# A change to a kernel

A Trainium2 kernel in Tile for eight cores. Each change is traced through the code before it is run; then its result is given, and at the end why.

## The inputs

From the reference program:

~~~python
kernel_name = 'mk_prb_d1_jaxref_r8_ec6bf3'
_drawn_inputs = setup_float32
def setup_float32(seed: int=0):
    np.random.seed(seed)
    _w = jnp.asarray
    def _L0_attn_setup():
        import jax, jax.numpy as jnp
        import numpy as np
        import math
        EMB = 128
        HEADS = 16
        B, S = (2, 256)
        key = jax.random.key(0)
        k_x, k_wq, k_bq, k_wu, k_bu = jax.random.split(key, 5)
        lim = 1.0 / math.sqrt(EMB)
        x = jax.random.normal(k_x, (B, S, EMB), dtype=jnp.float32)
        wq = jax.random.uniform(k_wq, (EMB, EMB), jnp.float32, -lim, lim)
        bq = jax.random.uniform(k_bq, (EMB,), jnp.float32, -lim, lim)
        wu = jax.random.uniform(k_wu, (EMB, EMB), jnp.float32, -lim, lim)
        bu = jax.random.uniform(k_bu, (EMB,), jnp.float32, -lim, lim)
        return {'x': x, 'wq': wq, 'bq': bq, 'wu': wu, 'bu': bu}
    _L0_attn_in = _L0_attn_setup()
    def _L0_ffn_setup():
        import jax, jax.numpy as jnp
        import numpy as np
        D_IN, D_HID = (128, 512)
        def _ternary(key, shape):
            return jax.random.randint(key, shape, -1, 2).astype(jnp.float32)
        def _tlin(x, w, s):
            return jnp.einsum('bsi,oi->bso', x, w) * s
        key = jax.random.key(0)
        ks = jax.random.split(key, 12)
        inv = lambda fan: 1.0 / np.sqrt(fan).astype(np.float32)
        return {'x': jax.random.normal(ks[0], (4, 256, D_IN), dtype=jnp.float32), 'w1_w': _ternary(ks[1], (D_HID, D_IN)), 'w1_s': jax.random.uniform(ks[2], (D_HID,), dtype=jnp.float32) * inv(D_IN), 'w2_w': _ternary(ks[3], (D_HID, D_IN)), 'w2_s': jax.random.uniform(ks[4], (D_HID,), dtype=jnp.float32) * inv(D_IN), 'h1_w': _ternary(ks[5], (D_HID, D_HID)), 'h1_s': jax.random.uniform(ks[6], (D_HID,), dtype=jnp.float32) * inv(D_HID), 'h2_w': _ternary(ks[7], (D_HID, D_HID)), 'h2_s': jax.random.uniform(ks[8], (D_HID,), dtype=jnp.float32) * inv(D_HID), 'w3_w': _ternary(ks[9], (D_IN, D_HID)), 'w3_s': jax.random.uniform(ks[10], (D_IN,), dtype=jnp.float32) * inv(D_HID)}
    _L0_ffn_in = _L0_ffn_setup()
    _d = {'L0_attn_x': _L0_attn_in['x'], 'L0_attn_wq': _L0_attn_in['wq'], 'L0_attn_bq': _L0_attn_in['bq'], 'L0_attn_wu': _L0_attn_in['wu'], 'L0_attn_bu': _L0_attn_in['bu'], 'L0_ffn_w1_w': _L0_ffn_in['w1_w'], 'L0_ffn_w1_s': _L0_ffn_in['w1_s'], 'L0_ffn_w2_w': _L0_ffn_in['w2_w'], 'L0_ffn_w2_s': _L0_ffn_in['w2_s'], 'L0_ffn_h1_w': _L0_ffn_in['h1_w'], 'L0_ffn_h1_s': _L0_ffn_in['h1_s'], 'L0_ffn_h2_w': _L0_ffn_in['h2_w'], 'L0_ffn_h2_s': _L0_ffn_in['h2_s'], 'L0_ffn_w3_w': _L0_ffn_in['w3_w'], 'L0_ffn_w3_s': _L0_ffn_in['w3_s']}
    _x0 = _d['L0_attn_x']
    _d['L0_attn_x'] = jax.random.normal(jax.random.fold_in(jax.random.key(0), 1), (32, 256, 128), dtype=_x0.dtype)
    del _x0
    return _d
def setup_float32(seed=0):
    import zlib
    import numpy as np
    out = dict(_drawn_inputs(seed))
    spreads = {}
    factors = {}
    for name, (base, spread) in spreads.items():
        noise = np.random.default_rng([zlib.crc32(name.encode()), seed]).standard_normal(out[name].shape)
        drawn = base * np.exp(spread * noise) if base else spread * noise
        out[name] = jnp.asarray(drawn.astype(out[name].dtype))
    for name, factor in factors.items():
        out[name] = (out[name] * factor).astype(out[name].dtype)
    return out
def setup_inputs():
    return {k: jnp.asarray(v).astype(jnp.bfloat16) for k, v in setup_float32(0).items()}
~~~

## The kernel

This version passes the check below.

~~~python
from contextlib import ExitStack
from concourse import mybir
from concourse.masks import make_identity
F32 = mybir.dt.float32
BF = mybir.dt.bfloat16
AF = mybir.ActivationFunctionType
OP = mybir.AluOpType
AX = mybir.AxisListType
ET = mybir.EngineType
def input_shard_spec():
    return {"L0_attn_x": (("core_a", "core_b", "hbm"), None, None)}
def kernel(tc, ins, outs):
    with ExitStack() as st:
        _body(tc, ins, outs, st)
def _body(tc, ins, outs, st):
    nc = tc.nc
    out = outs[0]
    x_d = ins["L0_attn_x"]
    sb = st.enter_context(tc.sbuf_pool(name="sb", bufs=1))
    pp = st.enter_context(tc.sbuf_pool(name="pp", bufs=3))
    psS = st.enter_context(tc.psum_pool(name="psS", bufs=3))
    psM = st.enter_context(tc.psum_pool(name="psM", bufs=1))
    st.enter_context(tc.manual_schedule(engines={ET.PE, ET.Activation, ET.DVE, ET.SP}))
    def sbt(name, shape, dt=BF):
        return sb.tile(shape, dt, name=name)
    def big():
        return psS.tile([128, 2, 512], F32, name="S")
    M0 = psM.tile([128, 512], F32, name="M0")
    M1 = psM.tile([128, 512], F32, name="M1")
    slots = [M0[:, 0:256], M0[:, 256:512], M1[:, 256:512]]
    sidx = [0]
    def slot():
        sidx[0] += 1
        return slots[sidx[0] % 3]
    xs = sbt("xs", [128, 4, 2, 128])
    xv = x_d.rearrange("b (p a) e -> p b a e", a=2)
    nc.sync.dma_start(out=xs[:, 0:2], in_=xv[:, 0:2])
    nc.scalar.dma_start(out=xs[:, 2:4], in_=xv[:, 2:4])
    sv = sbt("sv", [128, 4, 4])
    for i, k in enumerate(["w1_s", "w2_s", "h1_s", "h2_s"]):
        nc.scalar.dma_start(out=sv[:, i, :], in_=ins["L0_ffn_" + k].rearrange("(p c) -> p c", c=4))
    zz = sbt("zz", [128, 512])
    nc.vector.memset(zz[:], 0.0)
    bq4 = sbt("bq4", [128, 16])
    nc.vector.memset(bq4[:], 0.0)
    eps = sbt("eps", [128, 1], F32)
    nc.vector.memset(eps[:], 1e-5)
    wqz = sbt("wqz", [128, 16, 32])
    nc.vector.memset(wqz[:], 0.0)
    w1n = sbt("w1n", [128, 4, 128])
    nc.sync.dma_start(out=w1n[:], in_=ins["L0_ffn_w1_w"].rearrange("(p c) i -> p c i", c=4))
    wqn = sbt("wqn", [128, 128])
    nc.sync.dma_start(out=wqn[:], in_=ins["L0_attn_wq"][:, :])
    w2n = sbt("w2n", [128, 4, 128])
    nc.sync.dma_start(out=w2n[:], in_=ins["L0_ffn_w2_w"].rearrange("(p c) i -> p c i", c=4))
    bqT = ins["L0_attn_bq"].rearrange("(j d) -> d j", d=8)
    for r in range(4):
        nc.sync.dma_start(out=bq4[32 * r:32 * r + 8, :], in_=bqT)
    h1n = sbt("h1n", [128, 4, 512])
    nc.sync.dma_start(out=h1n[:], in_=ins["L0_ffn_h1_w"].rearrange("(p c) i -> p c i", c=4))
    wun = sbt("wun", [128, 128])
    nc.sync.dma_start(out=wun[:], in_=ins["L0_attn_wu"][:, :])
    h2n = sbt("h2n", [128, 4, 512])
    nc.sync.dma_start(out=h2n[:], in_=ins["L0_ffn_h2_w"].rearrange("(p c) i -> p c i", c=4))
    w3n = sbt("w3n", [128, 512])
    nc.sync.dma_start(out=w3n[:], in_=ins["L0_ffn_w3_w"][:, :])
    ident = sbt("ident", [128, 128])
    make_identity(nc, ident[:])
    I32 = sbt("I32", [128, 4, 8])
    nc.gpsimd.tensor_copy(I32[:], ident[:].rearrange("p (x q) -> p x q", x=4)[:, :, 0:8])
    sf = sbt("sf", [128, 4, 4], F32)
    nc.gpsimd.tensor_copy(sf[:], sv[:])
    ws = [sbt("w1s", [128, 4, 128]), sbt("w2s", [128, 4, 128]), sbt("h1s", [128, 4, 512]), sbt("h2s", [128, 4, 512])]
    def wscale(i, src):
        for c in range(4):
            nc.gpsimd.tensor_scalar(out=ws[i][:, c, :], in0=src[:, c, :], scalar1=sf[:, i, c:c + 1], scalar2=None, op0=OP.mult)
    wscale(0, w1n)
    wscale(1, w2n)
    Vsb = sbt("Vsb", [128, 16, 2, 4, 9])
    nc.gpsimd.memset(Vsb[:, :, :, :, 8:9], 1.0)
    wscale(2, h1n)
    s3b = sbt("s3b", [128, 128])
    nc.gpsimd.dma_start(out=s3b[:], in_=ins["L0_ffn_w3_s"].rearrange("(o e) -> o e", o=1).to_broadcast([128, 128]))
    bub = sbt("bub", [128, 128])
    nc.gpsimd.dma_start(out=bub[:], in_=ins["L0_attn_bu"].rearrange("(o e) -> o e", o=1).to_broadcast([128, 128]))
    wscale(3, h2n)
    wur = sbt("wur", [128, 4, 4, 4, 8])
    wv = wun[:].rearrange("e (h b j d) -> e h j b d", h=2, b=4, j=2)
    for h in range(2):
        for jj in range(2):
            nc.gpsimd.tensor_copy(wur[:, 2 * h + jj], wv[:, h, jj].rearrange("e b (o d) -> e b o d", o=1).to_broadcast([128, 4, 4, 8]))
    resid = sbt("resid", [128, 8, 128], F32)
    nc.gpsimd.tensor_tensor(out=resid[:], in0=xs[:].rearrange("p b a e -> p (b a) e"),
                            in1=bub[:].rearrange("p (o e) -> p o e", o=1).to_broadcast([128, 8, 128]), op=OP.add)
    wt = big()
    def warm(n):
        for _ in range(n):
            nc.tensor.matmul(wt[:, 0, :], lhsT=zz[:, 0:128], rhs=zz[:], start=True, stop=True, skip_group_check=True)
    st6 = sbt("st6", [128, 8, 6], F32)
    mv = sbt("mv", [128, 8, 2], F32)
    sd = sbt("sd", [128, 8], F32)
    rstd = sbt("rstd", [128, 8], F32)
    nb = sbt("nb", [128, 8], F32)
    xn = sbt("xn", [128, 8, 128])
    xT = sbt("xT", [128, 1024])
    w12T = sbt("w12T", [128, 8, 128])
    def stats(i):
        nc.vector.bn_stats(out=st6[:, i, :], in_=xs[:, i // 2, i % 2, :])
    def aggr(hf):
        for i in range(4 * hf, 4 * hf + 4):
            nc.vector.bn_aggr(out=mv[:, i, :], in_=st6[:, i, :])
    def rs(hf):
        s4 = slice(4 * hf, 4 * hf + 4)
        nc.vector.reciprocal(out=rstd[:, s4], in_=sd[:, s4])
        nc.vector.scalar_tensor_tensor(out=nb[:, s4], in0=mv[:, s4, 0], scalar=-1.0, in1=rstd[:, s4], op0=OP.mult, op1=OP.mult)
    def sq(hf):
        s4 = slice(4 * hf, 4 * hf + 4)
        nc.scalar.activation(out=sd[:, s4], in_=mv[:, s4, 1], func=AF.Sqrt, bias=eps[:, 0:1])
    def nrm_v(i):
        nc.vector.tensor_scalar(out=xn[:, i, :], in0=xs[:, i // 2, i % 2, :], scalar1=mv[:, i, 0:1],
                                scalar2=rstd[:, i:i + 1], op0=OP.subtract, op1=OP.mult)
    def nrm_a(i):
        nc.scalar.activation(out=xn[:, i, :], in_=xs[:, i // 2, i % 2, :], func=AF.Identity, scale=rstd[:, i:i + 1], bias=nb[:, i:i + 1])
    def tr_mm(tv, srcs):
        for q, sr in enumerate(srcs):
            nc.tensor.transpose(tv[:, q * 128:q * 128 + 128], sr, ident[:])
    def bf(ap):
        return ap.bitcast(BF)
    xb = bf(M1[:])
    wb = bf(M0[:])
    warm(6)
    tr_mm(wb[:, 0:512], [ws[0][:, c, :] for c in range(4)])
    tr_mm(xb[:, 0:128], [wqn[:]])
    warm(2)
    tr_mm(wb[:, 512:1024], [ws[1][:, c, :] for c in range(4)])
    for i in range(4):
        stats(i)
    aggr(0)
    sq(0)
    stats(4)
    stats(5)
    nc.scalar.copy(wqz[:, :, 0:8], xb[:, 0:128].rearrange("p (j d) -> p j d", d=8))
    rs(0)
    nrm_v(0)
    nrm_v(1)
    nc.scalar.copy(w12T[:, 0:4].rearrange("p c o -> p (c o)"), wb[:, 0:512])
    nrm_a(2)
    nrm_a(3)
    stats(6)
    stats(7)
    aggr(1)
    sq(1)
    tr_mm(xb[:, 256:768], [xn[:, i, :] for i in range(4)])
    rs(1)
    nc.vector.tensor_copy(xT[:, 0:512], xb[:, 256:768])
    nrm_v(4)
    nrm_v(5)
    nrm_a(6)
    nrm_a(7)
    KX = sbt("KX", [128, 16, 16, 16])
    sil = sbt("sil", [128, 4, 1024])
    hT = sbt("hT", [128, 4, 1024])
    def q_piece(jq):
        ps = big()
        pv = ps[:].rearrange("k t (j y q) -> k (t j) y q", j=2, y=16)
        for jj in range(4):
            for r in range(4):
                nc.tensor.matmul(pv[32 * r:32 * r + 32, jj].rearrange("k y (a q) -> k y a q", a=2), lhsT=wqz[:, 4 * jq + jj, :],
                                 rhs=xT[:, 256 * r:256 * r + 256].rearrange("k (a y q) -> k y a q", a=2, y=16),
                                 start=True, stop=True, skip_group_check=True)
        nc.vector.tensor_tensor(out=KX[:, :, 4 * jq:4 * jq + 4].rearrange("k y j q -> k j y q"), in0=pv,
                                in1=bq4[:, 4 * jq:4 * jq + 4].rearrange("k (j o q) -> k j o q", o=1, q=1).to_broadcast([128, 4, 16, 16]), op=OP.add)
    ab = [M0, M1]
    def a_piece(u):
        hf, c = u // 4, u % 4
        ps = ab[u % 2]
        cs = slice(512 * hf, 512 * hf + 512)
        nc.tensor.matmul(ps[:], lhsT=w12T[:, c, :], rhs=xT[:, cs], start=True, stop=True, skip_group_check=True)
        nc.scalar.activation(out=sil[:, c, cs], in_=ps[:], func=AF.Silu)
    def b_piece(c, k):
        cs = slice(256 * k, 256 * k + 256)
        ps = slot()
        nc.tensor.matmul(ps, lhsT=w12T[:, 4 + c, :], rhs=xT[:, cs], start=True, stop=True, skip_group_check=True)
        nc.vector.tensor_tensor(out=hT[:, c, cs], in0=ps, in1=sil[:, c, cs], op=OP.mult)
    def v_piece(y4):
        ps = slot()
        for y in range(4):
            for h in range(2):
                o = (2 * y + h) * 32
                nc.tensor.matmul(ps[:, o:o + 32], lhsT=KX[:, y4 + y, 8 * h:8 * h + 8].rearrange("k j q -> k (j q)"),
                                 rhs=I32[:].rearrange("p x i -> p (x i)"), start=True, stop=True, skip_group_check=True)
        nc.vector.tensor_copy(Vsb[:, y4:y4 + 4, :, :, 0:8].rearrange("p y h x i -> p (y h x) i"),
                              ps.rearrange("p (k i) -> p k i", i=8))
    SC = 1.0 / (128.0 ** 0.5)
    On = sbt("On", [128, 16, 2, 4, 8])
    OT = sbt("OT", [128, 2, 4, 16, 8])
    rec = sbt("rec", [128, 16, 8], F32)
    pre = sbt("pre", [128, 4, 1024])
    g1 = sbt("g1", [128, 4, 1024])
    g2 = sbt("g2", [128, 4, 1024])
    Ps = {}
    def fill(y):
        Ss = [big(), big()]
        for h in range(2):
            for r in range(4):
                nc.tensor.matmul(Ss[r // 2][:, r % 2, 256 * h:256 * h + 256],
                                 lhsT=KX[32 * r:32 * r + 32, y, 8 * h:8 * h + 8].rearrange("k j q -> k (j q)"),
                                 rhs=KX[32 * r:32 * r + 32, y].rearrange("k j q -> k (j q)"), start=True, stop=True, skip_group_check=True)
        P = pp.tile([128, 4, 2, 256], BF, name="P")
        Ps[y] = (P, Ss)
    def expo(y, rp):
        P, Ss = Ps[y]
        nc.scalar.activation(out=P[:, 2 * rp:2 * rp + 2].rearrange("p r h q -> p (r h q)"), in_=Ss[rp][:].rearrange("p r q -> p (r q)"),
                             func=AF.Exp, scale=SC)
    def av(y, rp):
        P, _ = Ps[y]
        pov = M1[:, 0:216].rearrange("p (y h x i) -> p y h x i", y=3, h=2, x=4)
        for r in (2 * rp, 2 * rp + 1):
            for hq in range(2):
                for h in range(2):
                    nc.tensor.matmul(pov[:, y % 3, hq, r, :], lhsT=P[:, r, h, 128 * hq:128 * hq + 128], rhs=Vsb[:, y, h, r, :],
                                     start=h == 0, stop=h == 1, skip_group_check=True)
    def norm(y0, n):
        pk = M1[:, 0:72 * n].rearrange("p (k i) -> p k i", i=9)
        rk = rec[:, y0:y0 + n].rearrange("p y k -> p (y k)")
        nc.vector.reciprocal(out=rk, in_=pk[:, :, 8])
        nc.vector.tensor_tensor(out=On[:, y0:y0 + n].rearrange("p y h x d -> p (y h x) d"), in0=pk[:, :, 0:8],
                                in1=rk.rearrange("p (k o) -> p k o", o=1).to_broadcast([128, 8 * n, 8]), op=OP.mult)
        for hq in range(2):
            nc.vector.transpose(out=OT[:, hq, :, y0:y0 + n].rearrange("p k y q -> p y k q"),
                                in_=On[:, y0:y0 + n, hq].rearrange("p y x d -> p y (x d)"))
    def h1_piece(k, co):
        cs = slice(256 * k, 256 * k + 256)
        ps = slot()
        for ci in range(4):
            nc.tensor.matmul(ps, lhsT=h1T[:, 4 * co + ci, :], rhs=hT[:, ci, cs], start=ci == 0, stop=ci == 3, skip_group_check=True)
        nc.vector.tensor_copy(pre[:, co, cs], ps)
    h1T = sbt("h1T", [128, 16, 128])
    h2T = sbt("h2T", [128, 16, 128])
    w3T = sbt("w3T", [128, 4, 128])
    WUZ = sbt("WUZ", [128, 4, 4, 128])
    mx = sbt("mx", [128, 4], F32)
    def hw_tr(dst, src, co):
        tv = bf(slot())
        tr_mm(tv, [src[:, co, :].rearrange("p (q c) -> p c q", c=4)[:, ci, :] for ci in range(4)])
        nc.vector.tensor_copy(dst[:, 4 * co:4 * co + 4].rearrange("p c o -> p (c o)"), tv)
    def w3_tr():
        tv = bf(slot())
        tr_mm(tv, [w3n[:].rearrange("p (q c) -> p c q", c=4)[:, ci, :] for ci in range(4)])
        nc.vector.tensor_tensor(out=w3T[:], in0=tv.rearrange("p (c o) -> p c o", c=4),
                                in1=s3b[:].rearrange("p (c o) -> p c o", c=1).to_broadcast([128, 4, 128]), op=OP.mult)
    def wu_tr(k2):
        if k2 == 0:
            nc.vector.tensor_reduce(out=mx[:], in_=ident[:].rearrange("p (b x d) -> p x b d", b=4, x=4), axis=AX.XY, op=OP.add)
        ps = slot()
        for k in range(2):
            nc.tensor.matmul(ps[:, k * 128:k * 128 + 128], lhsT=wur[:, 2 * k2 + k].rearrange("e b x d -> e (b x d)"), rhs=ident[:],
                             start=True, stop=True, skip_group_check=True)
        for xq in range(4):
            nc.vector.tensor_scalar(out=WUZ[:, 2 * k2:2 * k2 + 2, xq, :], in0=ps.rearrange("p (k e) -> p k e", k=2), scalar1=mx[:, xq:xq + 1],
                                    scalar2=None, op0=OP.mult)
    a_piece_0 = M0
    tr_mm(xb[:, 0:512], [xn[:, i, :] for i in range(4, 8)])
    nc.scalar.copy(w12T[:, 4:8].rearrange("p c o -> p (c o)"), wb[:, 512:1024])
    nc.vector.tensor_copy(xT[:, 512:1024], xb[:, 0:512])
    a_piece(0)
    q_piece(0)
    a_piece(1)
    q_piece(1)
    a_piece(2)
    q_piece(2)
    a_piece(3)
    a_piece(4)
    q_piece(3)
    a_piece(5)
    a_piece(6)
    a_piece(7)
    v_piece(0)
    fill(0)
    for k in range(4):
        hw_tr(h1T, ws[2], k)
    for c in range(4):
        b_piece(c, 0)
    v_piece(4)
    L = lambda f, *a: (lambda: f(*a))
    jobs = {y: [] for y in range(16)}
    for n in range(16):
        jobs[min(n, 15)].append(L(h1_piece, n // 4, n % 4))
        if n < 12:
            jobs[n].append(L(b_piece, n % 4, 1 + n // 4))
    jobs[4].append(L(v_piece, 8))
    jobs[7].append(L(v_piece, 12))
    for k in range(4):
        jobs[6 + 2 * k].append(L(hw_tr, h2T, ws[3], k))
    jobs[13].append(w3_tr)
    jobs[14].append(L(wu_tr, 0))
    jobs[15].append(L(wu_tr, 1))
    for y in range(16):
        expo(y, 0)
        expo(y, 1)
        if y + 1 < 16:
            fill(y + 1)
        av(y, 0)
        js = jobs.get(y, [])
        half = (len(js) + 1) // 2
        for j in js[:half]:
            j()
        av(y, 1)
        for j in js[half:]:
            j()
        if y % 3 == 2 or y == 15:
            norm(y - y % 3, y % 3 + 1)
    Yt = big()
    yb = sbt("yb", [128, 4, 2, 128])
    evs = [sbt("ev%d" % k, [128, 8, 256]) for k in range(4)]
    with tc.collective(replica_groups=[list(range(8))], shared_outs=[e[:] for e in evs], sems=4) as cc:
        for k in range(4):
            cs = slice(256 * k, 256 * k + 256)
            nc.scalar.activation(out=g1[:, :, cs], in_=pre[:, :, cs], func=AF.Gelu)
        for a in range(2):
            for k in range(4):
                nc.tensor.matmul(Yt[:, a, :], lhsT=OT[:, k // 2, 2 * (k % 2) + a].rearrange("p y q -> p (y q)"),
                                 rhs=WUZ[:, k].rearrange("p x e -> p (x e)"), start=k == 0, stop=False, skip_group_check=True)
        Hs = {}
        def h2_mm(k):
            cs = slice(256 * k, 256 * k + 256)
            H = Hs[k] = big()
            for co in range(4):
                for ci in range(4):
                    nc.tensor.matmul(H[:, co // 2, 256 * (co % 2):256 * (co % 2) + 256], lhsT=h2T[:, 4 * co + ci, :], rhs=g1[:, ci, cs],
                                     start=ci == 0, stop=ci == 3, skip_group_check=True)
            nc.scalar.activation(out=g2[:, :, cs], in_=H[:].rearrange("p t (c q) -> p (t c) q", c=2), func=AF.Gelu)
        def fin(k):
            for a in range(2):
                for ci in range(4):
                    nc.tensor.matmul(Yt[:, a, 128 * k:128 * k + 128], lhsT=g2[:, ci, 256 * k + 128 * a:256 * k + 128 * a + 128],
                                     rhs=w3T[:, ci, :], start=False, stop=ci == 3, skip_group_check=True)
            nc.vector.tensor_tensor(out=yb[:, k], in0=Yt[:, :, 128 * k:128 * k + 128], in1=resid[:, 2 * k:2 * k + 2], op=OP.add)
            cc.remote_dma_broadcast_einops(evs[k][:], yb[:, k].rearrange("p a e -> p (a e)"), remote_sem=cc.sems[k], repeat="R p f -> S p R f")
        h2_mm(0)
        h2_mm(1)
        fin(0)
        h2_mm(2)
        fin(1)
        h2_mm(3)
        fin(2)
        fin(3)
        for k in range(4):
            cc.wait_inc(cc.sems[k], 16, acquire=[evs[k][:]])
    ov = out.rearrange("(R b) (p a) e -> p R b (a e)", R=8, a=2)
    for k in range(4):
        nc.sync.dma_start(out=ov[:, :, k, :], in_=evs[k][:])
~~~

## The check

Each version is built for the chip and then run in the instruction-level simulator with its race detector on. The run must end, and the outputs must be finite and agree with the reference within bounds. A version can fail by a data race, a semaphore race, a deadlock, NaN or inf, wrong values, a read of memory that it has not written, or a refusal by the build. The simulator fills memory that was never written with NaN and refuses most reads of bytes that still belong to an earlier tile. Tile gives a tile its slot at its first write; tiles of one tag take their slots in the order in which the code first writes them, while other ready work may be reordered; a deadlock over slots is found when the kernel is built.

## Change 1, to the kernel above

~~~diff
--- before.py
+++ after.py
@@ -19,19 +19,20 @@
     sb = st.enter_context(tc.sbuf_pool(name="sb", bufs=1))
     pp = st.enter_context(tc.sbuf_pool(name="pp", bufs=3))
     psS = st.enter_context(tc.psum_pool(name="psS", bufs=3))
-    psM = st.enter_context(tc.psum_pool(name="psM", bufs=1))
-    st.enter_context(tc.manual_schedule(engines={ET.PE, ET.Activation, ET.DVE, ET.SP}))
+    psM = st.enter_context(tc.psum_pool(name="psM", bufs=2))
+    st.enter_context(tc.manual_schedule(engines={ET.PE, ET.Activation, ET.DVE, ET.SP, ET.Pool}))
     def sbt(name, shape, dt=BF):
         return sb.tile(shape, dt, name=name)
     def big():
         return psS.tile([128, 2, 512], F32, name="S")
-    M0 = psM.tile([128, 512], F32, name="M0")
-    M1 = psM.tile([128, 512], F32, name="M1")
-    slots = [M0[:, 0:256], M0[:, 256:512], M1[:, 256:512]]
-    sidx = [0]
-    def slot():
-        sidx[0] += 1
-        return slots[sidx[0] % 3]
+    def bank():
+        return psM.tile([128, 512], F32, name="M")
+    cur = [None]
+    def slot(first=False):
+        if first:
+            cur[0] = bank()
+            return cur[0][:, 0:256]
+        return cur[0][:, 256:512]
     xs = sbt("xs", [128, 4, 2, 128])
     xv = x_d.rearrange("b (p a) e -> p b a e", a=2)
     nc.sync.dma_start(out=xs[:, 0:2], in_=xv[:, 0:2])
@@ -68,22 +69,17 @@
     make_identity(nc, ident[:])
     I32 = sbt("I32", [128, 4, 8])
     nc.gpsimd.tensor_copy(I32[:], ident[:].rearrange("p (x q) -> p x q", x=4)[:, :, 0:8])
-    sf = sbt("sf", [128, 4, 4], F32)
-    nc.gpsimd.tensor_copy(sf[:], sv[:])
-    ws = [sbt("w1s", [128, 4, 128]), sbt("w2s", [128, 4, 128]), sbt("h1s", [128, 4, 512]), sbt("h2s", [128, 4, 512])]
-    def wscale(i, src):
-        for c in range(4):
-            nc.gpsimd.tensor_scalar(out=ws[i][:, c, :], in0=src[:, c, :], scalar1=sf[:, i, c:c + 1], scalar2=None, op0=OP.mult)
-    wscale(0, w1n)
-    wscale(1, w2n)
     Vsb = sbt("Vsb", [128, 16, 2, 4, 9])
     nc.gpsimd.memset(Vsb[:, :, :, :, 8:9], 1.0)
-    wscale(2, h1n)
     s3b = sbt("s3b", [128, 128])
     nc.gpsimd.dma_start(out=s3b[:], in_=ins["L0_ffn_w3_s"].rearrange("(o e) -> o e", o=1).to_broadcast([128, 128]))
     bub = sbt("bub", [128, 128])
     nc.gpsimd.dma_start(out=bub[:], in_=ins["L0_attn_bu"].rearrange("(o e) -> o e", o=1).to_broadcast([128, 128]))
-    wscale(3, h2n)
+    sf = sbt("sf", [128, 4, 4], F32)
+    nc.gpsimd.tensor_copy(sf[:], sv[:])
+    h2s = sbt("h2s", [128, 4, 512])
+    for c in range(4):
+        nc.gpsimd.tensor_scalar(out=h2s[:, c, :], in0=h2n[:, c, :], scalar1=sf[:, 3, c:c + 1], scalar2=None, op0=OP.mult)
     wur = sbt("wur", [128, 4, 4, 4, 8])
     wv = wun[:].rearrange("e (h b j d) -> e h j b d", h=2, b=4, j=2)
     for h in range(2):
@@ -126,13 +122,14 @@
             nc.tensor.transpose(tv[:, q * 128:q * 128 + 128], sr, ident[:])
     def bf(ap):
         return ap.bitcast(BF)
-    xb = bf(M1[:])
-    wb = bf(M0[:])
+    xb = bf(wt[:, 1, :])
+    wb = bf(bank()[:])
+    xc = bf(bank()[:])
     warm(6)
-    tr_mm(wb[:, 0:512], [ws[0][:, c, :] for c in range(4)])
+    tr_mm(wb[:, 0:512], [w1n[:, c, :] for c in range(4)])
     tr_mm(xb[:, 0:128], [wqn[:]])
     warm(2)
-    tr_mm(wb[:, 512:1024], [ws[1][:, c, :] for c in range(4)])
+    tr_mm(wb[:, 512:1024], [w2n[:, c, :] for c in range(4)])
     for i in range(4):
         stats(i)
     aggr(0)
@@ -150,9 +147,9 @@
     stats(7)
     aggr(1)
     sq(1)
-    tr_mm(xb[:, 256:768], [xn[:, i, :] for i in range(4)])
+    tr_mm(xc[:, 0:512], [xn[:, i, :] for i in range(4)])
     rs(1)
-    nc.vector.tensor_copy(xT[:, 0:512], xb[:, 256:768])
+    nc.vector.tensor_copy(xT[:, 0:512], xc[:, 0:512])
     nrm_v(4)
     nrm_v(5)
     nrm_a(6)
@@ -160,30 +157,31 @@
     KX = sbt("KX", [128, 16, 16, 16])
     sil = sbt("sil", [128, 4, 1024])
     hT = sbt("hT", [128, 4, 1024])
-    def q_piece(jq):
-        ps = big()
-        pv = ps[:].rearrange("k t (j y q) -> k (t j) y q", j=2, y=16)
-        for jj in range(4):
+    def q_mm(pv, ph, j0, n):
+        for jj in range(n):
             for r in range(4):
-                nc.tensor.matmul(pv[32 * r:32 * r + 32, jj].rearrange("k y (a q) -> k y a q", a=2), lhsT=wqz[:, 4 * jq + jj, :],
-                                 rhs=xT[:, 256 * r:256 * r + 256].rearrange("k (a y q) -> k y a q", a=2, y=16),
+                nc.tensor.matmul(pv[32 * r:32 * r + 32, jj].rearrange("k y (a q) -> k y a q", a=2), lhsT=wqz[:, j0 + jj, :],
+                                 rhs=xT[:, 256 * r:256 * r + 256].rearrange("k (a y q) -> k y a q", a=2, y=16)[:, 8 * ph:8 * ph + 8],
                                  start=True, stop=True, skip_group_check=True)
-        nc.vector.tensor_tensor(out=KX[:, :, 4 * jq:4 * jq + 4].rearrange("k y j q -> k j y q"), in0=pv,
-                                in1=bq4[:, 4 * jq:4 * jq + 4].rearrange("k (j o q) -> k j o q", o=1, q=1).to_broadcast([128, 4, 16, 16]), op=OP.add)
-    ab = [M0, M1]
+        nc.vector.tensor_tensor(out=KX[:, 8 * ph:8 * ph + 8, j0:j0 + n].rearrange("k y j q -> k j y q"), in0=pv,
+                                in1=bq4[:, j0:j0 + n].rearrange("k (j o q) -> k j o q", o=1, q=1).to_broadcast([128, n, 8, 16]), op=OP.add)
+    def q_piece(jh):
+        q_mm(big()[:].rearrange("k t (j y q) -> k (t j) y q", j=4, y=8), 0, 8 * jh, 8)
+    def q_late(jq, first=False):
+        q_mm(bank()[:].rearrange("k (j y q) -> k j y q", j=4, y=8), 1, 4 * jq, 4)
     def a_piece(u):
         hf, c = u // 4, u % 4
-        ps = ab[u % 2]
+        ps = bank()
         cs = slice(512 * hf, 512 * hf + 512)
         nc.tensor.matmul(ps[:], lhsT=w12T[:, c, :], rhs=xT[:, cs], start=True, stop=True, skip_group_check=True)
-        nc.scalar.activation(out=sil[:, c, cs], in_=ps[:], func=AF.Silu)
-    def b_piece(c, k):
+        nc.scalar.activation(out=sil[:, c, cs], in_=ps[:], func=AF.Silu, scale=sf[:, 0, c:c + 1])
+    def b_piece(c, k, first=False):
         cs = slice(256 * k, 256 * k + 256)
-        ps = slot()
+        ps = slot(first)
         nc.tensor.matmul(ps, lhsT=w12T[:, 4 + c, :], rhs=xT[:, cs], start=True, stop=True, skip_group_check=True)
-        nc.vector.tensor_tensor(out=hT[:, c, cs], in0=ps, in1=sil[:, c, cs], op=OP.mult)
-    def v_piece(y4):
-        ps = slot()
+        nc.vector.scalar_tensor_tensor(out=hT[:, c, cs], in0=ps, scalar=sf[:, 1, c:c + 1], in1=sil[:, c, cs], op0=OP.mult, op1=OP.mult)
+    def v_piece(y4, first=False):
+        ps = slot(first)
         for y in range(4):
             for h in range(2):
                 o = (2 * y + h) * 32
@@ -212,16 +210,19 @@
         P, Ss = Ps[y]
         nc.scalar.activation(out=P[:, 2 * rp:2 * rp + 2].rearrange("p r h q -> p (r h q)"), in_=Ss[rp][:].rearrange("p r q -> p (r q)"),
                              func=AF.Exp, scale=SC)
-    def av(y, rp):
+    Oe = sbt("Oe", [128, 16, 72], F32)
+    def av(y):
         P, _ = Ps[y]
-        pov = M1[:, 0:216].rearrange("p (y h x i) -> p y h x i", y=3, h=2, x=4)
-        for r in (2 * rp, 2 * rp + 1):
+        cur[0] = bank()
+        pov = cur[0][:, 0:72].rearrange("p (h x i) -> p h x i", h=2, x=4)
+        for r in range(4):
             for hq in range(2):
                 for h in range(2):
-                    nc.tensor.matmul(pov[:, y % 3, hq, r, :], lhsT=P[:, r, h, 128 * hq:128 * hq + 128], rhs=Vsb[:, y, h, r, :],
+                    nc.tensor.matmul(pov[:, hq, r, :], lhsT=P[:, r, h, 128 * hq:128 * hq + 128], rhs=Vsb[:, y, h, r, :],
                                      start=h == 0, stop=h == 1, skip_group_check=True)
+        nc.vector.tensor_copy(Oe[:, y, :], cur[0][:, 0:72])
     def norm(y0, n):
-        pk = M1[:, 0:72 * n].rearrange("p (k i) -> p k i", i=9)
+        pk = Oe[:, y0:y0 + n].rearrange("p y (k i) -> p (y k) i", i=9)
         rk = rec[:, y0:y0 + n].rearrange("p y k -> p (y k)")
         nc.vector.reciprocal(out=rk, in_=pk[:, :, 8])
         nc.vector.tensor_tensor(out=On[:, y0:y0 + n].rearrange("p y h x d -> p (y h x) d"), in0=pk[:, :, 0:8],
@@ -229,87 +230,94 @@
         for hq in range(2):
             nc.vector.transpose(out=OT[:, hq, :, y0:y0 + n].rearrange("p k y q -> p y k q"),
                                 in_=On[:, y0:y0 + n, hq].rearrange("p y x d -> p y (x d)"))
-    def h1_piece(k, co):
+    def h1_piece(k, co, first=False):
         cs = slice(256 * k, 256 * k + 256)
-        ps = slot()
+        ps = slot(first)
         for ci in range(4):
             nc.tensor.matmul(ps, lhsT=h1T[:, 4 * co + ci, :], rhs=hT[:, ci, cs], start=ci == 0, stop=ci == 3, skip_group_check=True)
-        nc.vector.tensor_copy(pre[:, co, cs], ps)
+        nc.vector.tensor_scalar(out=pre[:, co, cs], in0=ps, scalar1=sf[:, 2, co:co + 1], scalar2=None, op0=OP.mult)
     h1T = sbt("h1T", [128, 16, 128])
     h2T = sbt("h2T", [128, 16, 128])
     w3T = sbt("w3T", [128, 4, 128])
     WUZ = sbt("WUZ", [128, 4, 4, 128])
     mx = sbt("mx", [128, 4], F32)
-    def hw_tr(dst, src, co):
-        tv = bf(slot())
+    def hw_tr(dst, src, co, first=False):
+        tv = bf(slot(first))
         tr_mm(tv, [src[:, co, :].rearrange("p (q c) -> p c q", c=4)[:, ci, :] for ci in range(4)])
         nc.vector.tensor_copy(dst[:, 4 * co:4 * co + 4].rearrange("p c o -> p (c o)"), tv)
-    def w3_tr():
-        tv = bf(slot())
+    def w3_tr(first=False):
+        tv = bf(slot(first))
         tr_mm(tv, [w3n[:].rearrange("p (q c) -> p c q", c=4)[:, ci, :] for ci in range(4)])
         nc.vector.tensor_tensor(out=w3T[:], in0=tv.rearrange("p (c o) -> p c o", c=4),
                                 in1=s3b[:].rearrange("p (c o) -> p c o", c=1).to_broadcast([128, 4, 128]), op=OP.mult)
-    def wu_tr(k2):
+    def wu_tr(k2, first=False):
         if k2 == 0:
             nc.vector.tensor_reduce(out=mx[:], in_=ident[:].rearrange("p (b x d) -> p x b d", b=4, x=4), axis=AX.XY, op=OP.add)
-        ps = slot()
+        ps = slot(first)
         for k in range(2):
             nc.tensor.matmul(ps[:, k * 128:k * 128 + 128], lhsT=wur[:, 2 * k2 + k].rearrange("e b x d -> e (b x d)"), rhs=ident[:],
                              start=True, stop=True, skip_group_check=True)
         for xq in range(4):
             nc.vector.tensor_scalar(out=WUZ[:, 2 * k2:2 * k2 + 2, xq, :], in0=ps.rearrange("p (k e) -> p k e", k=2), scalar1=mx[:, xq:xq + 1],
                                     scalar2=None, op0=OP.mult)
-    a_piece_0 = M0
-    tr_mm(xb[:, 0:512], [xn[:, i, :] for i in range(4, 8)])
+    xd = bf(bank()[:])
+    tr_mm(xd[:, 0:512], [xn[:, i, :] for i in range(4, 8)])
     nc.scalar.copy(w12T[:, 4:8].rearrange("p c o -> p (c o)"), wb[:, 512:1024])
-    nc.vector.tensor_copy(xT[:, 512:1024], xb[:, 0:512])
+    nc.vector.tensor_copy(xT[:, 512:1024], xd[:, 0:512])
     a_piece(0)
+    a_piece(1)
     q_piece(0)
-    a_piece(1)
+    a_piece(2)
     q_piece(1)
-    a_piece(2)
-    q_piece(2)
     a_piece(3)
     a_piece(4)
-    q_piece(3)
     a_piece(5)
+    fill(0)
     a_piece(6)
     a_piece(7)
-    v_piece(0)
-    fill(0)
+    v_piece(0, True)
+    hw_tr(h1T, h1n, 0)
+    hw_tr(h1T, h1n, 1, True)
+    hw_tr(h1T, h1n, 2)
+    hw_tr(h1T, h1n, 3, True)
+    b_piece(0, 0)
+    b_piece(1, 0, True)
+    b_piece(2, 0)
+    b_piece(3, 0, True)
+    v_piece(4)
+    L = lambda f, *a: (lambda first: f(*a, first))
+    jobs = {y: [] for y in range(17)}
+    for n in range(12):
+        jobs[n].append(L(b_piece, n % 4, 1 + n // 4))
+    jobs[12].append(w3_tr)
+    jobs[13].append(L(wu_tr, 0))
+    jobs[14].append(L(wu_tr, 1))
+    for n in range(16):
+        jobs[n].append(L(h1_piece, n // 4, n % 4))
+    jobs[5].append(L(v_piece, 8))
+    jobs[6].append(L(v_piece, 12))
     for k in range(4):
-        hw_tr(h1T, ws[2], k)
-    for c in range(4):
-        b_piece(c, 0)
-    v_piece(4)
-    L = lambda f, *a: (lambda: f(*a))
-    jobs = {y: [] for y in range(16)}
-    for n in range(16):
-        jobs[min(n, 15)].append(L(h1_piece, n // 4, n % 4))
-        if n < 12:
-            jobs[n].append(L(b_piece, n % 4, 1 + n // 4))
-    jobs[4].append(L(v_piece, 8))
-    jobs[7].append(L(v_piece, 12))
-    for k in range(4):
-        jobs[6 + 2 * k].append(L(hw_tr, h2T, ws[3], k))
-    jobs[13].append(w3_tr)
-    jobs[14].append(L(wu_tr, 0))
-    jobs[15].append(L(wu_tr, 1))
+        jobs[7 + 2 * k].append(L(hw_tr, h2T, h2s, k))
+    def run_jobs(js):
+        for i, j in enumerate(js):
+            j(i % 2 == 1)
     for y in range(16):
         expo(y, 0)
         expo(y, 1)
         if y + 1 < 16:
             fill(y + 1)
-        av(y, 0)
-        js = jobs.get(y, [])
-        half = (len(js) + 1) // 2
-        for j in js[:half]:
-            j()
-        av(y, 1)
-        for j in js[half:]:
-            j()
-        if y % 3 == 2 or y == 15:
-            norm(y - y % 3, y % 3 + 1)
+        js = jobs[y]
+        if y == 0:
+            cur[0] = bank()
+        else:
+            av(y - 1)
+        if y and y % 4 == 0:
+            norm(y - 4, 4)
+        run_jobs(js)
+        if 1 <= y <= 4:
+            q_late(y - 1)
+    av(15)
+    norm(12, 4)
     Yt = big()
     yb = sbt("yb", [128, 4, 2, 128])
     evs = [sbt("ev%d" % k, [128, 8, 256]) for k in range(4)]
~~~

### Trace

1. The diff, hunk by hunk.
- Pools: `psM` goes to `bufs=2` with one tag "M" through `bank()`. `M0`, `M1` and `slots` go. `slot(first)` opens a bank or returns the upper half of `cur[0]`. Pool joins `manual_schedule`.
- Weights: `ws` and `wscale` go, only `h2s` stays prescaled, `sf` moves later.
- Prologue: `xb` becomes bank 1 of `wt`. `wb` and `xc` are new "M" tiles, raw `w1n` and `w2n` are transposed.
- `q_mm` writes `KX` by half `ph` of y: `q_piece` half 0, `q_late` half 1. The scales move into `a_piece`, `b_piece`, `h1_piece`.
- `av(y)` takes a bank and copies to the new `Oe`, which `norm` reads.
- `first` is added to the `_piece` and `_tr` helpers that call `slot`.
- `xd` is a third "M" tile, the prologue order changes, the jobs are re-dealt, `av` lags one step.

2. PSUM space. Tag "S" is 3 tiles of 2 banks, 6 banks. Tag "M" is 2 tiles of 1 bank. The total is 8, the count per partition given by the Trainium skill, "PSUM — Partial Sum Buffer". It fits exactly.

3. Prologue slots of "M". First writes in code order:
- `wb`, by `tr_mm(wb[:, 0:512], ...)`, slot A. Its last reader is `nc.scalar.copy(w12T[:, 4:8]..., wb[:, 512:1024])`.
- `xc`, by `tr_mm(xc[:, 0:512], ...)`, slot B. Its last reader is `nc.vector.tensor_copy(xT[:, 0:512], xc[:, 0:512])`.
- `xd`, by `tr_mm(xd[:, 0:512], ...)`, needs a free slot.

Does `xd` wait on something behind it? The release of `xc` comes earlier in the code, so slot B is free. The copy out of `wb` stands after the `xd` transposes, but on ACT, and depends only on the `w2n` transposes issued earlier on PE. Even if `xd` waited for slot A, no cycle forms. `a_piece(0)` and `a_piece(1)` then follow the releases of `wb` and `xd`, both earlier in the code.

4. Slots of "S". `wt` is the first tile. Its last PE access is `warm(2)` and its last reader is `nc.scalar.copy(wqz[:, :, 0:8], xb[:, 0:128]...)`. `warm` writes bank 0 and `xb` is bank 1, so they share no bank. `q_piece(0)` and `q_piece(1)` take the other two slots. `fill(0)` needs two: that of `wt` and that of `q_piece(0)`, freed by its DVE add. Both precede it. `fill(1)` follows `expo(0, 0)` and `expo(0, 1)` on ACT. Ahead of these on ACT are the Silu of `a_piece(6)` and `a_piece(7)`, whose matmuls precede `fill(1)` on PE. That chain is open.

5. `P` tiles, `bufs=3`. `expo(y, ·)` writes P(y) while P(y-1) waits for `av(y - 1)` in the same trip. P(y-3) was read in trip y-2. Two or three are live, which three slots hold.

6. "M" tiles in the loop. `run_jobs` passes `first = i % 2 == 1`.
- y=0: new bank, `b_piece(0,1)` in its upper half, `h1_piece(0,0)` in a new bank.
- y=1: `av(0)` columns 0:72, `b_piece(1,1)` columns 256:512 of the same tile, `h1_piece(0,1)` new, `q_late(0)` new without touching `cur`.
- y=7: `av(6)`, `b_piece(3,2)` upper, `h1_piece(1,3)` new lower, `hw_tr(h2T, h2s, 0)` upper.
- y=13: `wu_tr(0)` upper, `h1_piece(3,1)` new, `hw_tr` k=3 upper.
- y=15: `av(14)`, `h1_piece(3,3)` upper.

Each half is written once per tile, and each tile's readers precede the next tile's first write in the code, so no slot cycle exists. While a tile is live, the PE and DVE accesses to its bank lie within that one tile, where Tile serialises them. The groups in a bank follow one another in PE program order, so a later `start=True` clears bits only of finished groups.

7. Producers of `KX`. `q_piece(jh)` gives `pv` of shape (8, 8, 16) per partition, 1024 fp32, and writes `KX[:, 0:8, 8jh:8jh+8]`. Two calls cover y 0..7, all j. `q_late(jq)` writes `KX[:, 8:16, 4jq:4jq+4]` at the end of trips 1..4, covering j 0..15. Readers: `fill(8)` in trip 7, `v_piece(8)` in trip 5, `v_piece(12)` in trip 6, all after trip 4. `v_piece(0)`, `v_piece(4)` and `fill(0)` read y below 8, after `q_piece(1)`. `Vsb` for `av(8)` in trip 9 is written in trip 5. Output slices of 128 columns at offsets jj·128 stay inside a bank.

8. Order of `b_piece` and `h1_piece`. `h1_piece(k, co)` reads `hT[:, 0:4, 256k:256k+256]`. k=0 comes from the prologue. k=1 is written in trips 0..3 and first read at n=4. k=2 is written in 4..7 and read from 8. k=3 is written in 8..11 and read from 12. `h1T` is complete before the loop, and `sil` after `a_piece(7)`. Every read has its writer ahead of it.

9. Scales. `sv[:, i, :]` is loaded with `(p c) -> p c`, so `sf[p, i, c]` is the scale of row 4p+c. The matmul with `w12T[:, c, :]` puts row 4p+c on partition p, and `h1T[:, 4*co+ci, :]` puts row 4p+co on partition p. The Trainium skill, "ScalarE: Activation LUTs", gives func(scale·in + bias) with a per-partition pointer scale, so Silu sees the scaled value. `b_piece` computes (ps·s2)·sil with one PSUM input. Its SBUF operands start at partition 0. `h1_piece` scales before Gelu. The mathematics is unchanged, and the weights are now exact ternary values.

10. `norm`. `Oe[:, y]` holds 72 values as (hq, r, 9). `norm(0,4)` runs in trip 4 after `av(3)`, likewise 4 at trip 8 and 8 at trip 12. `norm(12, 4)` follows `av(15)`. `pk` is [128, 32, 9], matching `rec[:, y0:y0+4]` of 32 and the broadcast `8 * n`. All 16 rows are covered.

11. Call signatures. `L` passes `first` last: `hw_tr(h2T, h2s, k, first)` and `wu_tr(k2, first)` match, and so does `w3_tr(first)`, which `run_jobs` calls without `L`. `WUZ` and `w3T` are written by trip 14, before the collective.

12. Pool in program order. Its queue before the collective: identity, `I32`, `Vsb` memset, two DMAs, `sf`, `h2s`, `wur`, `resid`. Each waits only on input DMAs or earlier Pool work, never on PE, ACT or DVE compute. `sf` is written by `nc.gpsimd.tensor_copy(sf[:], sv[:])` before `a_piece(0)` reads it. The lines of `make_identity` and `cc.remote_dma_broadcast_einops` are not printed. SBUF loses three weight copies and gains 4608 bytes of `Oe`.

13. Weighing. No fault is certain. The riskiest new access is `tr_mm(xd[:, 0:512], ...)`, a third tile on a two-slot tag while `wb` is live. It is closed by `nc.vector.tensor_copy(xT[:, 0:512], xc[:, 0:512])`, which frees a slot earlier. Next is the late `KX` half, closed by `q_late(3)` in trip 4 preceding `v_piece(8)` in trip 5. The forecast is that the version builds, runs and agrees with the reference.

Verdict before the run: it passes the check (chance of passing: 80 in 100).

### Result

The version passed the check.

## Why change 1 passed

A near version read memory that it had not written, or went out of bounds:

~~~text
concourse.bass_interp.WorkerFailure: Worker process crashed during simulation: 1 (exit code 1), 2 (exit code 1), 3 (exit code 1), 4 (exit code 1), 5 (exit code 1), 6 (exit code 1), 7 (exit code 1), 8 (exit code 1)
Worker 1 raised RuntimeError: Attempt to read data for sbuf tensor KX_234 (id: 36) accessed memory that's uninitialized
(The other workers' errors are in this exception's `raised`, and on stderr.)
~~~

From that version to this one:

~~~diff
--- before.py
+++ after.py
@@ -295,5 +295,5 @@
     for n in range(16):
         jobs[n].append(L(h1_piece, n // 4, n % 4))
-    jobs[3].append(L(v_piece, 8))
+    jobs[5].append(L(v_piece, 8))
     jobs[6].append(L(v_piece, 12))
     for k in range(4):
~~~

The fragile place is the split of `KX`. `q_piece(0)` and `q_piece(1)` write only `KX[:, 0:8]` before the loop. Rows 8..15 come from `q_late(y - 1)` under `if 1 <= y <= 4`, four j columns per call, placed after `run_jobs(js)`. So j 0..3, 4..7, 8..11 and 12..15 are written at the ends of trips 1, 2, 3 and 4.

`v_piece(8)` reads `KX[:, y4 + y, 8 * h:8 * h + 8]` for rows 8..11 and both h, that is all 16 j. The rule comes from the code: this read must stand after `q_late(3)`, so in trip 5 or later. `jobs[5].append(L(v_piece, 8))` meets it with no trip to spare. `v_piece(12)` in trip 6 and `fill(8)` in trip 7 follow, and `av(8)` first needs the `Vsb` rows in trip 9.

The near version had `jobs[3].append(L(v_piece, 8))`. In trip 3 only `q_late(0)` and `q_late(1)` precede the jobs, so j 8..15 of rows 8..11 are unwritten. The message names `KX_234` as read uninitialized. It names no instruction, but `v_piece(8)` is the only call that moved, and its h=1 matmuls are the ones that read j 8..15. On a chip (not run) that read would likely put stale SBUF bytes into `Vsb`.

The trace in hindsight. Step 7 decided it: it placed `q_late(3)` at the end of trip 4 and `v_piece(8)` in trip 5. Step 13 ranked this second, behind `xd`; the near version failed on `KX`.

Step 9 is too wide in "the weights are now exact ternary values": that holds for `w1n`, `w2n` and `h1n`, while `h2s` stays prescaled and `w3T` is still multiplied by `s3b`.

Step 6 rested on Tile serialising same-bank accesses, and step 12 on the unprinted `make_identity` and broadcast. The pass settles the slot doubts of steps 3 to 6 for the build and the rest for the simulator, not for the chip.

To carry over. When part of a buffer's writes is deferred into a loop, list per trip which index ranges are written, noting whether the write stands before or after that trip's jobs. Then check each scheduled reader's full range against that list.
